# Adapter-conditioned linear layers with a left mixing matrix over 32 pairs

A Trainium2 kernel in raw Bass, and a series of changes to it. Each change is traced through the code, then its result is given.

Setup folds the two dense layers into `FH` and `FL` and writes a table of adapter rows to `v_table`, from which GpSimd gathers one block per pair into `VP`. For each of `NP = 32` pairs TensorE runs `main` into one of three Y banks, `lr1` into one of two U banks, `lr2` on top of the Y bank and, for all pairs but the last, `left` into one of two Z banks; the last pair's left product goes to the `LASTB` banks. ScalarE copies the input and the intermediate results to a rounded high half (`xh`, `uh`, `yh`, `mh`) and VectorE subtracts to get the low half (`xl`, `ul`, `yl`, `ml`). SyncE loads inputs and stores from the three-slot buffer `OUT`. Each producing step raises its own counting semaphore, and consumers and slot reuse wait on counts derived from the pair index.

## The inputs

The reference program's inputs, by name, type and shape:

~~~text
x: float32 [64, 64, 512]
itok_B_1_198: int32 [64]
itok_B_0_7: int32 [64]
itok_B_0_6: int32 [64]
itok_B_0_3: int32 [64]
L0_cond_weights: float32 [200, 64, 64]
L1_cond_weights: float32 [8, 64, 64]
L2_cond_W: float32 [512, 512]
L2_cond_A: float32 [8, 16, 512]
L2_cond_Bm: float32 [8, 512, 16]
L2_cond_scalings: float32 [8]
L3_cond_W_base: float32 [512, 512]
L3_cond_Wt: float32 [512, 512]
L3_cond_A: float32 [4, 16, 512]
L3_cond_B_w: float32 [4, 512, 16]
L3_cond_Wp: float32 [512, 512]
L3_cond_scaling: float32 [4]
~~~

## The kernel

This version passes the check below.

~~~python
from contextlib import ExitStack
import concourse.bass as bass
from concourse import mybir
F32 = mybir.dt.float32
F32R = mybir.dt.float32r
I32 = mybir.dt.int32
ALU = mybir.AluOpType
ACT = mybir.ActivationFunctionType
ET = mybir.EngineType
NP = 32
KC = 4
NX = 4
NS = 4
NTA = 4
NV = 8
NM = 4
NY = 4
NO = 3
NU = 2
WARM = 5
QB = 4
NQ = NP // QB
VL = 4
CL_POOL = (0, 3)
A3T, B2T, B3T, A2T = 0, 256, 768, 1024
WA_COLS = 1536
ID, MB, MK, SC2, SC3, I2 = 0, 128, 130, 134, 135, 136
CC_COLS = 200
VROWS = 576
RG = 4
def build(nc, xT, wa, cc, w2, wbt, wt, wpt, w0t, w1, ivec, ireg, out):
    vd = nc.dram_tensor("v_table", (2 * VROWS, 512), F32).ap()
    vdh, vdl = vd[0:VROWS], vd[VROWS:2 * VROWS]
    with ExitStack() as ctx:
        def sb(name, shape, dt=F32):
            return ctx.enter_context(nc.sbuf_tensor(name, shape, dt))
        def sem(name):
            return ctx.enter_context(nc.semaphore(name))
        X = sb("X", [128, NX, 2, KC, 128])
        XS = sb("XS", [128, NS, KC, 256], F32R)
        FH = sb("FH", [128, KC, 512], F32R)
        FL = sb("FL", [128, KC, 512], F32R)
        TA2 = sb("TA2", [128, 8, 8, 16], F32R)
        TE = sb("TE", [128, 4, 8, 16], F32R)
        TAP = sb("TAP", [128, NTA, 8, 64], F32R)
        VP = sb("VP", [128, NV, 512], F32R)
        G3S = VP[:, :, :].rearrange("p (k h) n -> p k h n", h=2)
        BD0 = sb("BD0", [128, 2 * QB, 128])
        BD1 = sb("BD1", [128, 2 * QB, 128])
        W1I = sb("W1I", [128, 8, 64])
        MS = sb("MS", [128, NM, 2, 128], F32R)
        YS = sb("YS", [128, NY, 2, 512], F32R)
        W2S = YS
        OUT = sb("OUT", [128, NO, 2, 512])
        WPT = OUT[:, 0:2, :, :].rearrange("p a b n -> p (a b) n")
        B2S = sb("B2S", [128, KC, 2, 128], F32R)
        B3S = sb("B3S", [128, KC, 2, 64], F32R)
        A3S = sb("A3S", [128, KC, 2, 64], F32R)
        CU = sb("CU", [128, NU, 256])
        DU = sb("DU", [128, NU, 256])
        UU = sb("UU", [128, NU, 128])
        US = sb("US", [128, NU, 2, 128], F32R)
        WA = sb("WA", [128, WA_COLS])
        CC = sb("CC", [128, CC_COLS])
        W2 = sb("W2", [128, KC, 512])
        G3 = sb("G3", [128, KC, 512])
        WT = sb("WT", [128, KC, 512])
        T = WT
        W1R = sb("W1R", [128, 8, 64])
        PT = sb("PT", [128, KC, 2, 64])
        PTS = sb("PTS", [128, KC, 2, 64], F32R)
        HB = sb("HB", [128, 128], F32R)
        BPM = sb("BPM", [128, 4, 128], F32R)
        T3 = sb("T3", [128, 2, 512])
        BC = T3[:, 0, :]
        V3T = sb("V3T", [128, 2, 512], F32R)
        V2U = sb("V2U", [128, 512])
        PST = V2U
        WPS = sb("WPS", [128, KC, 2, 512], F32R)
        VTS = WPS
        IV = sb("IV", [128, 65], I32)
        IX = sb("IX", [128, 32], I32)
        IR = sb("IR", [1, 256], I32)
        bank = {n: ctx.enter_context(nc.psum_tensor(n, [128, 512], F32))
                for n in ("Y0", "Y1", "Y2", "Z0", "Z1", "U0", "U1", "M")}
        FB = [bank[n] for n in ("Y0", "Y1", "Z0", "Z1")]
        V2B, PB, V3B, BPB, PSB = bank["Y2"], bank["U0"], bank["U1"], bank["M"], bank["M"]
        CB = [bank[n] for n in ("U0", "U1", "M", "Y2")]
        BASEB, BTB = bank["U0"], bank["U1"]
        LASTB = [bank[f"Y{(NP - 3) % 3}"], bank[f"Y{(NP - 2) % 3}"]]
        def yb(i):
            return bank[f"Y{i % 3}"]
        def zb(i):
            return bank[f"Z{i % 2}"]
        def ub(i):
            return bank[f"U{i % 2}"]
        def f32(ap):
            return ap.bitcast(F32)
        def wa_k(at, n, k):
            return WA[:, at + n * k:at + n * (k + 1)]
        def ta2(h):
            return TA2[:, :, :, :].rearrange("p a (k h) r -> p h k a r", h=2)[:, h]
        def te(h):
            return TE[:, :, :, :].rearrange("p e (k h) r -> p h k e r", h=2)[:, h]
        def columns(h):
            return slice(256 * h, 256 * h + 256)
        sc2, sc3 = CC[:, SC2:SC2 + 1], CC[:, SC3:SC3 + 1]
        a2v = WA[:, A2T:A2T + 512].rearrange("p (k a r) -> p k a r", k=KC, a=8)
        b2v = WA[:, B2T:B2T + 512].rearrange("p (k n) -> p k n", k=KC)
        a3v = WA[:, A3T:A3T + 256].rearrange("p (k n) -> p k n", k=KC)
        b3v = WA[:, B3T:B3T + 256].rearrange("p (k n) -> p k n", k=KC)
        ptb = PB[:, 0:256].rearrange("p (k n) -> p k n", k=KC)
        btb = BTB[:, 0:256].rearrange("p (k e r) -> p k e r", k=KC, e=4)
        dma_ir, dma_iv, dma_cc, dma_wa, dma_a2t, dma_w1, dma_vt = (
            sem(f"dma_{n}") for n in ("ir", "iv", "cc", "wa", "a2t", "w1", "vt"))
        dma_w2 = [sem(f"dma_w2_{k}") for k in range(KC)]
        dma_wbt = [sem(f"dma_wbt_{k}") for k in range(KC)]
        dma_wt = [sem(f"dma_wt_{k}") for k in range(KC)]
        dma_wpt = [sem(f"dma_wpt_{k}") for k in range(KC)]
        dma_x = [sem(f"dma_x{s}") for s in range(NX)]
        dma_out = [sem(f"dma_out{s}") for s in range(NO)]
        dma_v = [sem(f"dma_v{s}") for s in range(NV)]
        dma_bd = [sem(f"dma_bd{s}") for s in range(2)]
        pe_warm, pe_ps, pe_p, pe_v3, pe_bp, pe_v2, pe_c, pe_base, pe_f, pe_bt = (
            sem(f"pe_{n}") for n in ("warm", "ps", "p", "v3", "bp", "v2", "c", "base", "f", "bt"))
        pe_m, pe_lr1, pe_main, pe_lr2, pe_left, pe_last = (
            sem(f"pe_{n}") for n in ("m", "lr1", "main", "lr2", "left", "last"))
        act_w2h, act_g3h, act_b2h, act_b3h, act_a3h, act_wth, act_pst, act_wph, act_pt, act_v3x, act_bph, act_v3h = (
            sem(f"act_{n}") for n in ("w2h", "g3h", "b2h", "b3h", "a3h", "wth", "pst", "wph", "pt", "v3x", "bph", "v3h"))
        act_a2h, act_v2u, act_ch, act_bc, act_fh, act_bth = (
            sem(f"act_{n}") for n in ("a2h", "v2u", "ch", "bc", "fh", "bth"))
        act_xh, act_mh, act_cu, act_uh, act_yh, act_out, act_last = (
            sem(f"act_{n}") for n in ("xh", "mh", "cu", "uh", "yh", "out", "last"))
        dve_zero, dve_g2, dve_g3, dve_g3h, dve_w2l, dve_g3l, dve_b2l, dve_b3l, dve_ix = (
            sem(f"dve_{n}") for n in ("zero", "g2", "g3", "g3h", "w2l", "g3l", "b2l", "b3l", "ix"))
        dve_wpl, dve_ptl, dve_v3a, dve_bpl, dve_bpm, dve_v3l, dve_a2l, dve_t, dve_cl = (
            sem(f"dve_{n}") for n in ("wpl", "ptl", "v3a", "bpl", "bpm", "v3l", "a2l", "t", "cl"))
        dve_fl, dve_btl, dve_w1i, dve_a3l, dve_wtl = (sem(f"dve_{n}") for n in ("fl", "btl", "w1i", "a3l", "wtl"))
        dve_xl, dve_tap, dve_ml, dve_du, dve_uu, dve_ul, dve_yl, dve_out = (
            sem(f"dve_{n}") for n in ("xl", "tap", "ml", "du", "uu", "ul", "yl", "out"))
        pool_zero, pool_cl, pool_bd = (sem(f"pool_{n}") for n in ("zero", "cl", "bd"))
        def wait_cl(eng, e):
            if e in CL_POOL:
                eng.wait_ge(pool_cl, CL_POOL.index(e) + 1)
            else:
                eng.wait_ge(dve_cl, e + 1 - sum(j < e for j in CL_POOL))
        def wait_out_slot(eng, g):
            if g >= NO:
                eng.wait_ge(dma_out[g % NO], 16 * (g // NO))
        I0R, I1R, IAR, IER = 0, 64, 128, 192
        def table_rows(eng_t, off, count, most):
            return nc.values_load_multi_w_load_instructions(
                IR[0:1, off:off + count], engines=[eng_t], min_val=0, max_val=most,
                skip_runtime_bounds_check_because="rows of the adapter tables, by the reference")[1]
        block = ctx.enter_context(nc.Block())
        @block.sync
        def _(sp):
            def load_x(g):
                if g >= NX:
                    sp.wait_ge(dve_xl, 2 * (g - NX) + 2)
                sp.dma_start(X[:, g % NX, :, :, :], xT[g]).then_inc(dma_x[g % NX], 16)
            def load_w2(k):
                sp.dma_start(W2[:, k, :], w2[:, k, :]).then_inc(dma_w2[k], 16)
            def load_g3(k):
                sp.dma_start(G3[:, k, :], wbt[:, k, :]).then_inc(dma_wbt[k], 16)
            sp.dma_start(CC[:, :], cc).then_inc(dma_cc, 16)
            load_w2(0)
            load_w2(1)
            load_g3(1)
            sp.dma_start(WA[:, 0:A2T], wa[:, 0:A2T]).then_inc(dma_wa, 16)
            for k in range(KC):
                sp.dma_start(WT[:, k, :], wt[:, k, :]).then_inc(dma_wt[k], 16)
            for k in range(KC):
                sp.dma_start(WPT[:, k, :], wpt[:, k, :]).then_inc(dma_wpt[k], 16)
            rows = {}
            def load_rows(q):
                a = table_rows(ET.SP, I0R + 2 * QB * q, 2 * QB, 199)
                b = table_rows(ET.SP, I1R + 2 * QB * q, 2 * QB, 7)
                for j in range(2 * QB):
                    rows[2 * QB * q + j] = (a[j], b[j])
            def load_w0(i):
                if i >= 2 * QB:
                    sp.wait_ge(pe_m, i - 2 * QB + 1)
                for b in range(2):
                    h = slice(64 * b, 64 * b + 64)
                    sp.dma_start(BD0[h, i % (2 * QB), h],
                                 w0t[bass.DynSlice(rows[2 * i + b][0], 1), :, :].rearrange("o r n -> (o r) n")
                                 ).then_inc(dma_bd[(i // QB) % 2], 16)
            def load_w1(i):
                for b in range(2):
                    h = slice(64 * b, 64 * b + 64)
                    sp.dma_start(BD1[h, i % (2 * QB), h],
                                 W1I[h, bass.DynSlice(rows[2 * i + b][1], 1), :].rearrange("p o n -> p (o n)")
                                 ).then_inc(dma_bd[(i // QB) % 2], 16)
            for k in range(2, KC):
                load_g3(k)
                load_w2(k)
            for h in range(2):
                sp.dma_start(W1R[64 * h:64 * h + 64, :, :], w1).then_inc(dma_w1, 16)
            load_x(0)
            sp.dma_start(WA[:, A2T:WA_COLS], wa[:, A2T:WA_COLS]).then_inc(dma_a2t, 16)
            load_x(1)
            sp.wait_ge(dma_ir, 16)
            sp.wait_ge(pool_zero, 1)
            load_rows(0)
            for i in range(QB):
                load_w0(i)
            sp.wait_ge(dve_w1i, 1)
            for i in range(QB):
                load_w1(i)
            sp.wait_ge(dve_v3l, 1)
            sp.dma_start(vd.rearrange("(h r) n -> r h n", h=2)[512:576], f32(V3T[0:64, :, :])).then_inc(dma_vt, 16)
            for e in range(4):
                sp.wait_ge(act_ch, e + 1)
                sp.dma_start(vdh[128 * e:128 * e + 128], f32(VTS[:, e, 0, :])).then_inc(dma_vt, 16)
            for e in (0, 1, 2, 3):
                wait_cl(sp, e)
                sp.dma_start(vdl[128 * e:128 * e + 128], f32(VTS[:, e, 1, :])).then_inc(dma_vt, 16)
            for g in range(2, NX):
                load_x(g)
            load_rows(1)
            for i in range(QB, 2 * QB):
                load_w0(i)
                load_w1(i)
            for g in range(NP // 2 - 2):
                if g + NX < NP // 2:
                    load_x(g + NX)
                if g + QB < NP // 2:
                    if g % 2 == 0:
                        load_rows(g // 2 + 2)
                    for i in (2 * g + 2 * QB, 2 * g + 2 * QB + 1):
                        load_w0(i)
                        load_w1(i)
                sp.wait_ge(act_out, 2 * g + 2)
                sp.dma_start(out[256 * g:256 * g + 256, :].rearrange("(j p) n -> p j n", p=128),
                             OUT[:, g % NO, :, :]).then_inc(dma_out[g % NO], 16)
            for i in range(NP - 4, NP - 2):
                sp.wait_ge(act_out, i + 1)
                sp.dma_start(out[128 * i:128 * i + 128, :], OUT[:, (i // 2) % NO, i % 2, :]
                             ).then_inc(dma_out[(i // 2) % NO], 16)
            i, slot = NP - 2, (NP // 2 - 1) % NO
            sp.wait_ge(dve_out, 1)
            sp.dma_start(out[128 * i:128 * i + 128, :], OUT[:, slot, 0, :]).then_inc(dma_out[slot], 16)
            i = NP - 1
            sp.wait_ge(act_last, 1)
            sp.dma_start(out[128 * i:128 * i + 128, columns(0)], OUT[:, slot, 1, columns(0)]
                         ).then_inc(dma_out[slot], 16)
            for s in range(NO):
                parts = [2 if g == NP // 2 - 2 else 3 if g == NP // 2 - 1 else 1 for g in range(s, NP // 2, NO)]
                sp.wait_ge(dma_out[s], 16 * sum(parts))
        @block.tensor
        def _(pe):
            pe.wait_ge(dve_zero, 1)
            z = UU[:, :, :].rearrange("p a n -> p (a n)")
            for n in range(WARM):
                pe.matmul(V2B[:, 0:256], UU[:, 0, :], z, start=True, stop=True)
            pe.matmul(V2B[:, 0:128], UU[:, 0, :], z[:, 0:128], start=True, stop=True).then_inc(pe_warm, 1)
            def f_terms(k, l, r, c):
                return pe.matmul(FB[c][:, :], W2S[:, k, l, 128 * c:128 * c + 128], G3S[:, k, r, :],
                                 start=(k + l + r == 0), stop=(k == KC - 1 and r == 1))
            def f_high(k):
                if k == 0:
                    pe.wait_ge(dve_g3h, 1)
                else:
                    pe.wait_ge(act_g3h, k)
                    pe.wait_ge(act_w2h, k + 2)
                for c in (1, 2, 3, 0):
                    if k == 0 and c < 2:
                        pe.wait_ge(act_w2h, 2 - c)
                    f_terms(k, 0, 0, c)
            def f_low2(k):
                pe.wait_ge(dve_w2l, k + 1)
                for c in range(KC):
                    f_terms(k, 1, 0, c)
            def f_low3(k):
                pe.wait_ge(dve_g3l, k + 1)
                for c in range(KC):
                    f_terms(k, 0, 1, c)
            def v2(k):
                pe.wait_ge(dve_g3l, k + 1)
                for l, r in ((0, 0), (0, 1), (1, 0)):
                    last = pe.matmul(V2B[:, :], B2S[:, k, l, :], G3S[:, k, r, :],
                                     start=(k + l + r == 0), stop=(k == KC - 1 and l == 1))
                return last
            f_high(0)
            f_low3(0)
            f_low2(0)
            f_high(1)
            f_low2(1)
            f_low3(1)
            pe.wait_ge(dve_b2l, 1)
            pe.wait_ge(pe_warm, 1)
            v2(0)
            v2(1)
            pe.wait_ge(dve_a3l, 1)
            for k in range(KC):
                pe.wait_ge(dve_wtl, k + 1)
                for r, half in enumerate((FH, FL)):
                    last = pe.matmul(PSB[:, :], A3S[:, k, :, :].rearrange("p h n -> p (h n)"), half[:, k, :],
                                     start=(k + r == 0), stop=(k + r == KC))
            last.then_inc(pe_ps, 1)
            pe.wait_ge(dve_b3l, 1)
            for k in range(KC):
                pe.wait_ge(dve_wpl, k + 1)
                for r in range(2):
                    last = pe.matmul(V3B[:, :], B3S[:, k, :, :].rearrange("p h n -> p (h n)"), WPS[:, k, r, :],
                                     start=(k + r == 0), stop=(k + r == KC))
            last.then_inc(pe_v3, 1)
            pe.wait_ge(act_pst, 1)
            pe.wait_ge(dma_cc, 16)
            for c in range(KC):
                last = pe.matmul(ptb[:, c, :], PST[:, 128 * c:128 * c + 128], CC[:, I2:I2 + 64],
                                 start=True, stop=True)
            last.then_inc(pe_p, 1)
            f_high(2)
            f_low2(2)
            f_low3(2)
            pe.wait_ge(act_pt, 2)
            pe.wait_ge(dma_wa, 16)
            for k in range(KC):
                last = pe.matmul(BPB[:, 0:128], PT[:, k, :, :].rearrange("p o n -> p (o n)"), wa_k(B2T, 128, k),
                                 start=(k == 0), stop=(k == KC - 1))
            last.then_inc(pe_bp, 1)
            v2(2)
            v2(3).then_inc(pe_v2, 1)
            pe.wait_ge(dve_bpm, 1)
            pe.wait_ge(dve_v3l, 1)
            for e in range(4):
                if e == 3:
                    pe.wait_ge(act_v2u, 1)
                pe.matmul(CB[e][:, :], BPM[:, e, :], V3T[:, 0, :], start=True, stop=False)
                pe.matmul(CB[e][:, :], BPM[:, e, :], V3T[:, 1, :], start=False, stop=True).then_inc(pe_c, 1)
            pe.wait_ge(dve_ptl, 1)
            pe.wait_ge(dve_w2l, KC)
            pe.wait_ge(dve_t, 1)
            for k in range(KC):
                for r in range(2):
                    last = pe.matmul(BASEB[:, :], PTS[:, k, :, :].rearrange("p h n -> p (h n)"), W2S[:, k, r, :],
                                     start=(k + r == 0), stop=(k + r == KC))
            last.then_inc(pe_base, 1)
            for c in range(KC):
                f_terms(KC - 1, 0, 0, c)
                f_terms(KC - 1, 1, 0, c)
                f_terms(KC - 1, 0, 1, c).then_inc(pe_f, 1)
            pe.wait_ge(act_bc, 1)
            pe.wait_ge(dve_t, 2)
            for c in range(KC):
                last = pe.matmul(BTB[:, 64 * c:64 * c + 64], BC[:, 128 * c:128 * c + 128], CC[:, I2:I2 + 64],
                                 start=True, stop=True)
            last.then_inc(pe_bt, 1)
            def main(i):
                pe.wait_ge(dve_xl, i + 1)
                if i == 2:
                    pe.wait_ge(dve_t, 4)
                elif i >= 3:
                    pe.wait_ge(dve_yl, i - 2)
                for k in range(KC):
                    if i == 0:
                        pe.wait_ge(dve_fl, k + 1)
                    hi, lo = XS[:, i % NS, k, 0:128], XS[:, i % NS, k, 128:256]
                    pe.matmul(yb(i)[:, :], hi, FH[:, k, :], start=(k == 0), stop=False)
                    pe.matmul(yb(i)[:, :], hi, FL[:, k, :], start=False, stop=False)
                    last = pe.matmul(yb(i)[:, :], lo, FH[:, k, :], start=False, stop=False)
                last.then_inc(pe_main, 1)
            def m(j):
                pe.wait_ge(pool_bd, 2 * j // QB + 1)
                if j == 0:
                    pe.wait_ge(dve_t, 3)
                else:
                    pe.wait_ge(dve_ml, j)
                for b in range(2):
                    s = (2 * j + b) % (2 * QB)
                    pe.matmul(bank["M"][:, 128 * b:128 * b + 128], BD0[:, s, :], BD1[:, s, :],
                              start=True, stop=True).then_inc(pe_m, 1)
            def lr1(i):
                pe.wait_ge(dve_xl, i + 1)
                pe.wait_ge(dve_tap, i + 1)
                if i >= 2:
                    pe.wait_ge(dve_du, i - 1)
                for k in range(KC):
                    last = pe.matmul(ub(i)[:, 0:256],
                                     TAP[:, i % NTA, 2 * k:2 * k + 2, :].rearrange("p h n -> p (h n)"),
                                     XS[:, i % NS, k, :], start=(k == 0), stop=(k == KC - 1))
                last.then_inc(pe_lr1, 1)
            def lr2(i):
                pe.wait_ge(dve_ul, i + 1)
                pe.wait_ge(dma_v[i % NV], 16 * (i // NV + 1))
                pe.matmul(yb(i)[:, :], US[:, i % NU, 0, :], VP[:, i % NV, :], start=False, stop=False)
                pe.matmul(yb(i)[:, :], US[:, i % NU, 1, :], VP[:, i % NV, :], start=False, stop=True
                          ).then_inc(pe_lr2, 1)
            def left_terms(o, i, c):
                mh, ml = MS[:, i % NM, 0, :], MS[:, i % NM, 1, :]
                pe.matmul(o, mh, YS[:, i % NY, 0, c], start=True, stop=False)
                pe.matmul(o, mh, YS[:, i % NY, 1, c], start=False, stop=False)
                return pe.matmul(o, ml, YS[:, i % NY, 0, c], start=False, stop=True)
            def left(i):
                pe.wait_ge(dve_yl, i + 1)
                pe.wait_ge(dve_ml, i // 2 + 1)
                if i >= 2:
                    pe.wait_ge(act_out, i - 1)
                left_terms(zb(i)[:, :], i, slice(0, 512)).then_inc(pe_left, 1)
            main(0)
            m(0)
            main(1)
            lr1(0)
            lr1(1)
            main(2)
            lr2(0)
            lr1(2)
            lr2(1)
            lr1(3)
            m(1)
            for i in range(3, NP - 1):
                main(i)
                lr2(i - 1)
                lr1(i + 1)
                if i % 2 and i > 3:
                    m(i // 2)
                left(i - 3)
            lr2(NP - 2)
            m(NP // 2 - 1)
            left(NP - 4)
            main(NP - 1)
            lr2(NP - 1)
            left(NP - 3)
            left(NP - 2)
            pe.wait_ge(dve_yl, NP)
            for h in range(2):
                left_terms(LASTB[h][:, 0:256], NP - 1, columns(h)).then_inc(pe_last, 1)
        @block.scalar
        def _(act):
            def copy(out_, in_):
                return act.activation(out_, in_, ACT.Copy)
            def xh(i):
                g = i // 2
                act.wait_ge(dma_x[g % NX], 16 * (g // NX + 1))
                if i >= NS:
                    act.wait_ge(pe_main, i - NS + 1)
                    act.wait_ge(pe_lr1, i - NS + 1)
                copy(XS[:, i % NS, :, 0:128], X[:, g % NX, i % 2, :, :]).then_inc(act_xh, 1)
            def cu(i):
                act.wait_ge(pe_lr1, i + 1)
                if i >= NU:
                    act.wait_ge(dve_du, i - NU + 1)
                copy(CU[0:64, i % NU, :], ub(i)[64:128, 0:256])
                copy(CU[64:128, i % NU, :], ub(i)[0:64, 0:256]).then_inc(act_cu, 1)
            def uh(i):
                act.wait_ge(dve_uu, i + 1)
                if i >= NU:
                    act.wait_ge(pe_lr2, i - NU + 1)
                for b in range(2):
                    c = slice(64 * b, 64 * b + 64)
                    last = act.activation(US[:, i % NU, 0, c], UU[:, i % NU, c], ACT.Copy,
                                          scale=CC[:, MB + b:MB + b + 1])
                last.then_inc(act_uh, 1)
            def mh(j):
                act.wait_ge(pe_m, 2 * j + 2)
                if 2 * j >= NM:
                    act.wait_ge(pe_left, 2 * j - NM + 2)
                s = 2 * j % NM
                copy(MS[:, s:s + 2, 0, :], bank["M"][:, 0:256].rearrange("p (b n) -> p b n", b=2)).then_inc(act_mh, 1)
            def yh(i):
                act.wait_ge(pe_lr2, i + 1)
                if i >= NY:
                    act.wait_ge(pe_left, i - NY + 1)
                copy(YS[:, i % NY, 0, :], yb(i)[:, :]).then_inc(act_yh, 1)
            def out_copy(i):
                act.wait_ge(pe_left, i + 1)
                wait_out_slot(act, i // 2)
                copy(OUT[:, (i // 2) % NO, i % 2, :], zb(i)[:, :]).then_inc(act_out, 1)
            def w2h(k):
                act.wait_ge(dve_g2, k + 1)
                copy(W2S[:, k, 0, :], W2[:, k, :]).then_inc(act_w2h, 1)
            def g3h(k):
                act.wait_ge(dve_g3, k + 1)
                copy(G3S[:, k, 0, :], G3[:, k, :]).then_inc(act_g3h, 1)
            def ch(e):
                act.wait_ge(dve_t, e + 1)
                copy(VTS[:, e, 0, :], T[:, e, :]).then_inc(act_ch, 1)
            def fh(c):
                act.wait_ge(pe_f, c + 1)
                copy(FH[:, c, :], FB[c][:, :]).then_inc(act_fh, 1)
            act.dma_start(G3[:, 0, :], wbt[:, 0, :]).then_inc(dma_wbt[0], 16)
            act.wait_ge(dma_w2[0], 16)
            copy(W2S[:, 0, 0, 128:512], W2[:, 0, 128:512]).then_inc(act_w2h, 1)
            act.wait_ge(dve_g2, 1)
            copy(W2S[:, 0, 0, 0:128], W2[:, 0, 0:128]).then_inc(act_w2h, 1)
            w2h(1)
            g3h(1)
            act.wait_ge(dma_wa, 16)
            copy(B2S[:, :, 0, :], b2v).then_inc(act_b2h, 1)
            copy(A3S[:, :, 0, :], a3v).then_inc(act_a3h, 1)
            copy(B3S[:, :, 0, :], b3v).then_inc(act_b3h, 1)
            for k in range(KC):
                act.wait_ge(dma_wt[k], 16)
                copy(FH[:, k, :], WT[:, k, :]).then_inc(act_wth, 1)
            for k in range(KC):
                act.wait_ge(dma_wpt[k], 16)
                copy(WPS[:, k, 0, :], WPT[:, k, :]).then_inc(act_wph, 1)
            act.wait_ge(pe_ps, 1)
            copy(PST[:, :], PSB[:, :]).then_inc(act_pst, 1)
            g3h(2)
            w2h(2)
            act.wait_ge(pe_v3, 1)
            copy(T3[0:64, 0, :], V3B[64:128, :])
            copy(T3[64:128, 0, :], V3B[0:64, :]).then_inc(act_v3x, 1)
            act.wait_ge(pe_p, 1)
            copy(PTS[:, :, 0, :], ptb).then_inc(act_pt, 1)
            copy(PT[:, :, :, :], ptb.rearrange("p k (o n) -> p k o n", o=1).broadcast_to([128, KC, 2, 64])
                 ).then_inc(act_pt, 1)
            g3h(3)
            act.wait_ge(dma_cc, 16)
            act.wait_ge(dve_v3a, 1)
            act.activation(V3T[:, 0, :], T3[:, 1, :], ACT.Copy, scale=sc3).then_inc(act_v3h, 1)
            w2h(3)
            act.wait_ge(pe_bp, 1)
            copy(HB[:, :], BPB[:, 0:128]).then_inc(act_bph, 1)
            act.wait_ge(dma_a2t, 16)
            copy(ta2(0), a2v).then_inc(act_a2h, 1)
            act.wait_ge(pe_v2, 1)
            act.activation(V2U[:, :], V2B[:, :], ACT.Copy, scale=sc2).then_inc(act_v2u, 1)
            xh(0)
            ch(0)
            ch(1)
            ch(2)
            ch(3)
            act.wait_ge(pe_base, 1)
            copy(BC[:, :], BASEB[:, :]).then_inc(act_bc, 1)
            for c in range(KC):
                fh(c)
            act.wait_ge(pe_bt, 1)
            copy(te(0), btb).then_inc(act_bth, 1)
            xh(1)
            mh(0)
            xh(2)
            cu(0)
            cu(1)
            uh(0)
            uh(1)
            xh(3)
            yh(0)
            xh(4)
            yh(1)
            cu(2)
            xh(5)
            uh(2)
            for i in range(3, NP):
                cu(i)
                if i % 2 == 0:
                    mh(i // 2 - 1)
                if i > 3:
                    out_copy(i - 4)
                uh(i)
                if i + 3 < NP:
                    xh(i + 3)
                yh(i - 1)
            mh(NP // 2 - 1)
            out_copy(NP - 4)
            yh(NP - 1)
            out_copy(NP - 3)
            slot = (NP // 2 - 1) % NO
            act.wait_ge(pe_last, 1)
            wait_out_slot(act, NP // 2 - 1)
            copy(OUT[:, slot, 1, columns(0)], LASTB[0][:, 0:256]).then_inc(act_last, 1)
            act.wait_ge(dve_out, 2)
            act.dma_start(out[128 * (NP - 1):128 * NP, columns(1)], OUT[:, slot, 1, columns(1)]
                          ).then_inc(dma_out[slot], 16)
        @block.vector
        def _(dve):
            rows = {}
            def load_rows(g):
                a = table_rows(ET.DVE, IAR + 2 * RG * g, 2 * RG, 7)
                e = table_rows(ET.DVE, IER + 2 * RG * g, 2 * RG, 3)
                for b in range(2 * RG):
                    rows[2 * RG * g + b] = (a[b], e[b])
            def minus(dst, src, high):
                return dve.tensor_tensor(dst, src, f32(high), ALU.subtract)
            def xl(i):
                dve.wait_ge(act_xh, i + 1)
                minus(XS[:, i % NS, :, 128:256], X[:, (i // 2) % NX, i % 2, :, :],
                      XS[:, i % NS, :, 0:128]).then_inc(dve_xl, 1)
            def tap(i):
                if i >= NTA:
                    dve.wait_ge(pe_lr1, i - NTA + 1)
                if i == 0:
                    dve.wait_ge(dve_btl, 1)
                    dve.wait_ge(dve_a2l, 1)
                for b in range(2):
                    a, e = rows[2 * i + b]
                    c = 32 * b
                    dve.tensor_copy(TAP[:, i % NTA, :, c:c + 16],
                                    TA2[:, bass.DynSlice(a, 1), :, :].rearrange("p o k r -> p (o k) r"))
                    last = dve.tensor_copy(TAP[:, i % NTA, :, c + 16:c + 32],
                                           TE[:, bass.DynSlice(e, 1), :, :].rearrange("p o k r -> p (o k) r"))
                last.then_inc(dve_tap, 1)
            def du(i):
                dve.wait_ge(act_cu, i + 1)
                if i >= NU:
                    dve.wait_ge(dve_uu, i - NU + 1)
                dve.tensor_tensor(DU[:, i % NU, :], ub(i)[:, 0:256], CU[:, i % NU, :], ALU.add).then_inc(dve_du, 1)
            def uu(i):
                dve.wait_ge(dve_du, i + 1)
                if i == 0:
                    dve.wait_ge(pe_warm, 1)
                if i >= NU:
                    dve.wait_ge(act_uh, i - NU + 1)
                    dve.wait_ge(dve_ul, i - NU + 1)
                d = DU[:, i % NU, :]
                dve.tensor_tensor(UU[:, i % NU, :], d[:, 0:128], d[:, 128:256], ALU.add).then_inc(dve_uu, 1)
            def ul(i):
                dve.wait_ge(act_uh, i + 1)
                for b in range(2):
                    c = slice(64 * b, 64 * b + 64)
                    last = dve.scalar_tensor_tensor(out=US[:, i % NU, 1, c], in0=UU[:, i % NU, c],
                                                    scalar=CC[:, MB + b:MB + b + 1],
                                                    in1=f32(US[:, i % NU, 0, c]), op0=ALU.mult, op1=ALU.subtract)
                last.then_inc(dve_ul, 1)
            def ml(j):
                dve.wait_ge(act_mh, j + 1)
                s = 2 * j % NM
                minus(MS[:, s:s + 2, 1, :], bank["M"][:, 0:256].rearrange("p (b n) -> p b n", b=2),
                      MS[:, s:s + 2, 0, :]).then_inc(dve_ml, 1)
            def yl(i):
                dve.wait_ge(act_yh, i + 1)
                minus(YS[:, i % NY, 1, :], yb(i)[:, :], YS[:, i % NY, 0, :]).then_inc(dve_yl, 1)
            def g2(k):
                d = W2[:, k, 128 * k:128 * k + 128]
                dve.wait_ge(dma_w2[k], 16)
                dve.tensor_tensor(d, d, CC[:, ID:ID + 128], ALU.add).then_inc(dve_g2, 1)
            def g3(k):
                d = G3[:, k, 128 * k:128 * k + 128]
                dve.wait_ge(dma_wbt[k], 16)
                dve.tensor_tensor(d, d, CC[:, ID:ID + 128], ALU.add).then_inc(dve_g3, 1)
            def w2l(k):
                dve.wait_ge(act_w2h, k + 2)
                minus(W2S[:, k, 1, :], W2[:, k, :], W2S[:, k, 0, :]).then_inc(dve_w2l, 1)
            def g3l(k):
                if k == 0:
                    dve.wait_ge(dve_g3h, 1)
                else:
                    dve.wait_ge(act_g3h, k)
                minus(G3S[:, k, 1, :], G3[:, k, :], G3S[:, k, 0, :]).then_inc(dve_g3l, 1)
            def t(e):
                dve.wait_ge(pe_c, e + 1)
                if e == 0:
                    dve.wait_ge(act_v2u, 1)
                dve.scalar_tensor_tensor(out=T[:, e, :], in0=CB[e][:, :], scalar=sc2, in1=V2U[:, :],
                                         op0=ALU.mult, op1=ALU.add).then_inc(dve_t, 1)
            def cl(e):
                dve.wait_ge(act_ch, e + 1)
                minus(VTS[:, e, 1, :], T[:, e, :], VTS[:, e, 0, :]).then_inc(dve_cl, 1)
            def fl(c):
                dve.wait_ge(act_fh, c + 1)
                minus(FL[:, c, :], FB[c][:, :], FH[:, c, :]).then_inc(dve_fl, 1)
            dve.memset(UU[:, :, :], 0.0).then_inc(dve_zero, 1)
            dve.wait_ge(dma_cc, 16)
            g3(0)
            dve.wait_ge(dve_g3, 1)
            dve.tensor_copy(G3S[:, 0, 0, :], G3[:, 0, :]).then_inc(dve_g3h, 1)
            g2(0)
            g3l(0)
            w2l(0)
            g2(1)
            g3(1)
            w2l(1)
            g3l(1)
            dve.wait_ge(act_b2h, 1)
            minus(B2S[:, :, 1, :], b2v, B2S[:, :, 0, :]).then_inc(dve_b2l, 1)
            dve.wait_ge(act_a3h, 1)
            minus(A3S[:, :, 1, :], a3v, A3S[:, :, 0, :]).then_inc(dve_a3l, 1)
            dve.wait_ge(act_b3h, 1)
            minus(B3S[:, :, 1, :], b3v, B3S[:, :, 0, :]).then_inc(dve_b3l, 1)
            dve.wait_ge(dma_iv, 16)
            dve.tensor_scalar(IX[:, :], IV[:, 0:32], 16.0, None, ALU.mult)
            dve.tensor_scalar(IV[:, 32:64], IV[:, 32:64], 128.0, None, ALU.mult).then_inc(dve_ix, 1)
            dve.wait_ge(dve_ix, 1)
            dve.tensor_tensor(IX[:, :], IX[:, :], IV[:, 32:64], ALU.add).then_inc(dve_ix, 1)
            dve.wait_ge(dve_ix, 2)
            dve.tensor_tensor(IX[:, :], IX[:, :], IV[:, 64:65].broadcast_to([128, 32]), ALU.add
                              ).then_inc(dve_ix, 1)
            for k in range(KC):
                dve.wait_ge(act_wth, k + 1)
                minus(FL[:, k, :], WT[:, k, :], FH[:, k, :]).then_inc(dve_wtl, 1)
            for k in range(KC):
                dve.wait_ge(act_wph, k + 1)
                minus(WPS[:, k, 1, :], WPT[:, k, :], WPS[:, k, 0, :]).then_inc(dve_wpl, 1)
            g3(2)
            g2(2)
            g3(3)
            g3l(2)
            w2l(2)
            g2(3)
            dve.wait_ge(dma_w1, 32)
            dve.tensor_tensor(W1I[:, :, :], W1R[:, :, :],
                              CC[:, I2:I2 + 64].rearrange("p (o n) -> p o n", o=1).broadcast_to([128, 8, 64]),
                              ALU.add).then_inc(dve_w1i, 1)
            dve.wait_ge(act_v3x, 1)
            dve.tensor_tensor(T3[:, 1, :], V3B[:, :], T3[:, 0, :], ALU.add).then_inc(dve_v3a, 1)
            g3l(3)
            dve.wait_ge(act_pt, 2)
            minus(PTS[:, :, 1, :], PT[:, :, 0, :], PTS[:, :, 0, :]).then_inc(dve_ptl, 1)
            dve.wait_ge(act_v3h, 1)
            dve.scalar_tensor_tensor(out=V3T[:, 1, :], in0=T3[:, 1, :], scalar=sc3, in1=f32(V3T[:, 0, :]),
                                     op0=ALU.mult, op1=ALU.subtract).then_inc(dve_v3l, 1)
            dve.wait_ge(act_bph, 1)
            minus(HB[64:128, :], BPB[64:128, 0:128], HB[64:128, :]).then_inc(dve_bpl, 1)
            dve.wait_ge(dve_bpl, 1)
            dve.tensor_tensor(BPM[:, :, :], f32(HB[:, :]).rearrange("p (o n) -> p o n", o=1).broadcast_to([128, 4, 128]),
                              CC[:, MK:MK + 4].rearrange("p (e o) -> p e o", o=1).broadcast_to([128, 4, 128]),
                              ALU.mult).then_inc(dve_bpm, 1)
            w2l(3)
            t(0)
            t(1)
            t(2)
            t(3)
            cl(1)
            cl(2)
            xl(0)
            for c in range(KC):
                fl(c)
            dve.wait_ge(act_bth, 1)
            minus(te(1), btb, te(0)).then_inc(dve_btl, 1)
            xl(1)
            dve.wait_ge(act_a2h, 1)
            minus(ta2(1), a2v, ta2(0)).then_inc(dve_a2l, 1)
            dve.wait_ge(dma_ir, 16)
            load_rows(0)
            tap(0)
            tap(1)
            xl(2)
            tap(2)
            ml(0)
            tap(3)
            load_rows(1)
            du(0)
            uu(0)
            du(1)
            uu(1)
            ul(0)
            ul(1)
            tap(4)
            xl(3)
            yl(0)
            xl(4)
            yl(1)
            du(2)
            uu(2)
            xl(5)
            ul(2)
            for i in range(3, NP):
                du(i)
                uu(i)
                if i % 2 == 0:
                    ml(i // 2 - 1)
                ul(i)
                if i + 2 < NP:
                    if (i + 2) % RG == 0:
                        load_rows((i + 2) // RG)
                    tap(i + 2)
                if i + 3 < NP:
                    xl(i + 3)
                yl(i - 1)
            ml(NP // 2 - 1)
            yl(NP - 1)
            i = NP - 2
            dve.wait_ge(pe_left, i + 1)
            wait_out_slot(dve, i // 2)
            dve.tensor_copy(OUT[:, (i // 2) % NO, 0, :], zb(i)[:, :]).then_inc(dve_out, 1)
            dve.wait_ge(pe_last, 2)
            dve.tensor_copy(OUT[:, (i // 2) % NO, 1, columns(1)], LASTB[1][:, 0:256]).then_inc(dve_out, 1)
        @block.gpsimd
        def _(pool):
            def gather_v(i):
                if i >= VL:
                    pool.wait_ge(pe_lr2, i - VL + 1)
                pool.indirect_dma_start(out=f32(VP[:, i % NV, :]), out_offset=None, in_=vd,
                                        in_offset=bass.IndirectOffsetOnAxis(ap=IX[:, i:i + 1], axis=0)
                                        ).then_inc(dma_v[i % NV], 16)
            def diagonals(q):
                pool.wait_ge(dma_bd[q % 2], 16 * 4 * QB * (q // 2 + 1))
                r = slice(QB * (q % 2), QB * (q % 2) + QB)
                pool.tensor_tensor(BD0[:, r, :], BD0[:, r, :],
                                   CC[:, ID:ID + 128].rearrange("p (o n) -> p o n", o=1).broadcast_to([128, QB, 128]),
                                   ALU.add).then_inc(pool_bd, 1)
            def cl(e):
                pool.wait_ge(act_ch, e + 1)
                pool.tensor_tensor(VTS[:, e, 1, :], T[:, e, :], f32(VTS[:, e, 0, :]), ALU.subtract).then_inc(pool_cl, 1)
            pool.dma_start(IR[:, :], ireg).then_inc(dma_ir, 16)
            pool.dma_start(IV[:, :], ivec).then_inc(dma_iv, 16)
            pool.memset(BD0[:, :, :], 0.0)
            pool.memset(BD1[:, :, :], 0.0).then_inc(pool_zero, 1)
            pool.wait_ge(dma_cc, 16)
            cl(CL_POOL[0])
            pool.wait_ge(dve_xl, 1)
            cl(CL_POOL[1])
            diagonals(0)
            pool.wait_ge(dve_ix, 3)
            pool.wait_ge(dma_vt, 16 * 9)
            pool.wait_ge(pe_f, KC)
            for i in range(VL):
                gather_v(i)
            diagonals(1)
            for i in range(VL, NP):
                if i % QB == 1 and i // QB >= 2:
                    diagonals(i // QB)
                gather_v(i)
def kernel(x, itok_B_1_198, itok_B_0_7, itok_B_0_6, itok_B_0_3, L0_cond_weights, L1_cond_weights,
           L2_cond_W, L2_cond_A, L2_cond_Bm, L2_cond_scalings, L3_cond_W_base, L3_cond_Wt, L3_cond_A,
           L3_cond_B_w, L3_cond_Wp, L3_cond_scaling):
    import numpy as np
    import concourse.bacc as bacc
    from concourse.bass_utils import run_bass_kernel_spmd
    f = lambda a: np.asarray(a)
    x = f(x)
    i0, i1, ia, ie = (f(a) for a in (itok_B_1_198, itok_B_0_7, itok_B_0_6, itok_B_0_3))
    def chunks(m):
        n = m.shape[1]
        return m.reshape(4, 128, n).transpose(1, 0, 2).reshape(128, 4 * n)
    a2, b2, a3, b3 = f(L2_cond_A), f(L2_cond_Bm), f(L3_cond_A), f(L3_cond_B_w)
    wa = np.concatenate([
        chunks(a3.transpose(2, 0, 1).reshape(512, 64)),
        chunks(b2.transpose(1, 0, 2).reshape(512, 128)),
        chunks(b3.transpose(1, 0, 2).reshape(512, 64)),
        chunks(a2.transpose(2, 0, 1).reshape(512, 128))], axis=1)
    p = np.arange(128)
    masks = ((p // 32) % 2)[:, None] == np.arange(2)[None, :]
    mk = ((p // 16) % 4)[:, None] == np.arange(4)[None, :]
    sc2 = np.repeat(f(L2_cond_scalings), 16)[:, None]
    sc3 = np.concatenate([np.repeat(f(L3_cond_scaling), 16)] * 2)[:, None]
    eye = np.eye(64, dtype=np.float32)
    cc = np.concatenate([np.eye(128, dtype=np.float32), masks.astype(np.float32), mk.astype(np.float32),
                         sc2, sc3, np.concatenate([eye, eye])], axis=1)
    xT = x.reshape(4096, 512).T.reshape(4, 128, 16, 2, 128).transpose(2, 1, 3, 0, 4)
    layer = (p // 16) % 2
    icon = ((p // 64) * VROWS + layer * 512 + p % 16)[:, None].astype(np.int32)
    two, zero = (np.repeat(v.reshape(32, 2).T, 16, axis=0).reshape(2, 16, 32) for v in (ie, np.zeros_like(ie)))
    one = np.repeat(ia.reshape(32, 2).T, 16, axis=0).reshape(2, 16, 32)
    ivec = np.concatenate([
        np.concatenate([np.stack([one, two], axis=1).reshape(64, 32)] * 2),
        np.concatenate([np.stack([two, zero], axis=1).reshape(64, 32)] * 2),
        icon], axis=1)
    ireg = np.concatenate([i0, i1, ia, ie])[None, :]
    arrays = {
        "xT": xT, "wa": wa, "cc": cc,
        "w2": chunks(f(L2_cond_W)), "wbt": chunks(f(L3_cond_W_base).T),
        "wt": chunks(f(L3_cond_Wt)), "wpt": chunks(f(L3_cond_Wp).T),
        "w0t": f(L0_cond_weights).transpose(0, 2, 1),
        "w1": f(L1_cond_weights).transpose(1, 0, 2),
        "ivec": ivec, "ireg": ireg,
    }
    arrays = {n: np.ascontiguousarray(a) for n, a in arrays.items()}
    nc = bacc.Bacc("TRN2", target_bir_lowering=False, num_devices=1)
    ap = {n: nc.dram_tensor(n, a.shape, mybir.dt.from_np(a.dtype), kind="ExternalInput").ap()
          for n, a in arrays.items()}
    out = nc.dram_tensor("out", (64, 64, 512), F32, kind="ExternalOutput").ap()
    for n in ("w2", "wbt", "wt", "wpt"):
        ap[n] = ap[n].rearrange("p (k n) -> p k n", k=4)
    build(nc, **ap, out=out.rearrange("b c t -> (b c) t"))
    r = run_bass_kernel_spmd(nc, [arrays], core_ids=[0])
    return r.results[0]["out"]
~~~

## The check

Each version is built for the chip and then run in the instruction-level simulator with its race detector on. The run must end, and the outputs must be finite and agree with the reference within bounds. A version can fail by a data race (a PSUM bank conflict among them), a semaphore race, a deadlock, NaN or inf, wrong values, a read of memory that it has not written, or a refusal by the build. The simulator fills memory that was never written with NaN and refuses most reads of bytes that still belong to an earlier tile.

## Change 1, to the kernel above

~~~diff
--- before.py
+++ after.py
@@ -87,7 +87,8 @@
         V2B, PB, V3B, BPB, PSB = bank["Y2"], bank["U0"], bank["U1"], bank["M"], bank["M"]
         CB = [bank[n] for n in ("U0", "U1", "M", "Y2")]
         BASEB, BTB = bank["U0"], bank["U1"]
-        LASTB = [bank[f"Y{(NP - 3) % 3}"], bank[f"Y{(NP - 2) % 3}"]]
+        LASTY = [bank[f"Y{(NP - 1) % 3}"], bank[f"Y{(NP - 3) % 3}"]]
+        LASTB = [bank[f"Y{(NP - 2) % 3}"], bank["U0"]]
         def yb(i):
             return bank[f"Y{i % 3}"]
         def zb(i):
@@ -239,7 +240,7 @@
                 sp.dma_start(out[128 * i:128 * i + 128, :], OUT[:, (i // 2) % NO, i % 2, :]
                              ).then_inc(dma_out[(i // 2) % NO], 16)
             i, slot = NP - 2, (NP // 2 - 1) % NO
-            sp.wait_ge(dve_out, 1)
+            sp.wait_ge(act_out, i + 1)
             sp.dma_start(out[128 * i:128 * i + 128, :], OUT[:, slot, 0, :]).then_inc(dma_out[slot], 16)
             i = NP - 1
             sp.wait_ge(act_last, 1)
@@ -388,17 +389,15 @@
                 pe.matmul(yb(i)[:, :], US[:, i % NU, 0, :], VP[:, i % NV, :], start=False, stop=False)
                 pe.matmul(yb(i)[:, :], US[:, i % NU, 1, :], VP[:, i % NV, :], start=False, stop=True
                           ).then_inc(pe_lr2, 1)
-            def left_terms(o, i, c):
-                mh, ml = MS[:, i % NM, 0, :], MS[:, i % NM, 1, :]
-                pe.matmul(o, mh, YS[:, i % NY, 0, c], start=True, stop=False)
-                pe.matmul(o, mh, YS[:, i % NY, 1, c], start=False, stop=False)
-                return pe.matmul(o, ml, YS[:, i % NY, 0, c], start=False, stop=True)
             def left(i):
                 pe.wait_ge(dve_yl, i + 1)
                 pe.wait_ge(dve_ml, i // 2 + 1)
                 if i >= 2:
                     pe.wait_ge(act_out, i - 1)
-                left_terms(zb(i)[:, :], i, slice(0, 512)).then_inc(pe_left, 1)
+                mh, ml = MS[:, i % NM, 0, :], MS[:, i % NM, 1, :]
+                pe.matmul(zb(i)[:, :], mh, YS[:, i % NY, 0, :], start=True, stop=False)
+                pe.matmul(zb(i)[:, :], mh, YS[:, i % NY, 1, :], start=False, stop=False)
+                pe.matmul(zb(i)[:, :], ml, YS[:, i % NY, 0, :], start=False, stop=True).then_inc(pe_left, 1)
             main(0)
             m(0)
             main(1)
@@ -420,13 +419,31 @@
             lr2(NP - 2)
             m(NP // 2 - 1)
             left(NP - 4)
-            main(NP - 1)
-            lr2(NP - 1)
             left(NP - 3)
+            i = NP - 1
+            pe.wait_ge(dve_xl, NP)
+            for h in range(2):
+                o, c = LASTY[h][:, 0:256], columns(h)
+                pe.wait_ge(dve_yl, NP - 3 + h)
+                for k in range(KC):
+                    hi, lo = XS[:, i % NS, k, 0:128], XS[:, i % NS, k, 128:256]
+                    pe.matmul(o, hi, FH[:, k, c], start=(k == 0), stop=False)
+                    pe.matmul(o, hi, FL[:, k, c], start=False, stop=False)
+                    pe.matmul(o, lo, FH[:, k, c], start=False, stop=False)
+                if h == 0:
+                    pe.wait_ge(dve_ul, NP)
+                    pe.wait_ge(dma_v[i % NV], 16 * (i // NV + 1))
+                pe.matmul(o, US[:, i % NU, 0, :], VP[:, i % NV, c], start=False, stop=False)
+                pe.matmul(o, US[:, i % NU, 1, :], VP[:, i % NV, c], start=False, stop=True).then_inc(pe_lr2, 1)
             left(NP - 2)
-            pe.wait_ge(dve_yl, NP)
+            mh, ml = MS[:, i % NM, 0, :], MS[:, i % NM, 1, :]
             for h in range(2):
-                left_terms(LASTB[h][:, 0:256], NP - 1, columns(h)).then_inc(pe_last, 1)
+                o, c = LASTB[h][:, 0:256], columns(h)
+                pe.wait_ge(act_yh, NP + h)
+                pe.matmul(o, mh, YS[:, i % NY, 0, c], start=True, stop=False)
+                pe.matmul(o, ml, YS[:, i % NY, 0, c], start=False, stop=False)
+                pe.wait_ge(dve_yl, NP + h)
+                pe.matmul(o, mh, YS[:, i % NY, 1, c], start=False, stop=True).then_inc(pe_last, 1)
         @block.scalar
         def _(act):
             def copy(out_, in_):
@@ -556,13 +573,16 @@
                 yh(i - 1)
             mh(NP // 2 - 1)
             out_copy(NP - 4)
-            yh(NP - 1)
             out_copy(NP - 3)
+            i = NP - 1
+            for h in range(2):
+                act.wait_ge(pe_lr2, NP + h)
+                copy(YS[:, i % NY, 0, columns(h)], LASTY[h][:, 0:256]).then_inc(act_yh, 1)
+            out_copy(NP - 2)
             slot = (NP // 2 - 1) % NO
             act.wait_ge(pe_last, 1)
-            wait_out_slot(act, NP // 2 - 1)
             copy(OUT[:, slot, 1, columns(0)], LASTB[0][:, 0:256]).then_inc(act_last, 1)
-            act.wait_ge(dve_out, 2)
+            act.wait_ge(dve_out, 1)
             act.dma_start(out[128 * (NP - 1):128 * NP, columns(1)], OUT[:, slot, 1, columns(1)]
                           ).then_inc(dma_out[slot], 16)
         @block.vector
@@ -761,11 +781,11 @@
                     xl(i + 3)
                 yl(i - 1)
             ml(NP // 2 - 1)
-            yl(NP - 1)
-            i = NP - 2
-            dve.wait_ge(pe_left, i + 1)
+            i = NP - 1
+            for h in range(2):
+                dve.wait_ge(act_yh, NP + h)
+                minus(YS[:, i % NY, 1, columns(h)], LASTY[h][:, 0:256], YS[:, i % NY, 0, columns(h)]).then_inc(dve_yl, 1)
             wait_out_slot(dve, i // 2)
-            dve.tensor_copy(OUT[:, (i // 2) % NO, 0, :], zb(i)[:, :]).then_inc(dve_out, 1)
             dve.wait_ge(pe_last, 2)
             dve.tensor_copy(OUT[:, (i // 2) % NO, 1, columns(1)], LASTB[1][:, 0:256]).then_inc(dve_out, 1)
         @block.gpsimd
~~~

The change computes the last pair's `main`, `lr2` and left product in column halves through `LASTY` and `LASTB`, and moves `out_copy(NP - 2)` to ScalarE. Two things are to be checked: whether every bank in `LASTY` and `LASTB` has been read by its earlier readers before its new `start=True` matmul, and whether `pe_lr2`, `act_yh`, `dve_yl`, `act_out` and `dve_out` each reach the counts awaited.

With `NP = 32`, `LASTY` names Y1 and Y2, and `LASTB` names Y0 and U0. Y1 and Y2 were last read by `yl(28)` and `yl(29)`, each behind its `yh`; `pe.wait_ge(dve_yl, NP - 3 + h)` asks for 29, then 30. Y0 was last read by `yl(30)`, and `left(NP - 2)` waits for `dve_yl` 31. U0 was last read by `cu(30)` and `du(30)`; `pe.wait_ge(dve_ul, NP)` needs `ul(31)`, which follows `uh(31)`, `uu(31)` and 32 `du` increments, each behind its `cu`. All four banks are drained.

`pe_lr2`, `act_yh` and `dve_yl` each get 31 increments from pairs 0 to 30 and two from the halves, and the largest wait is 33. `act_out` gets 28 in the loop and three after it, the 31 that SyncE asks. `dve_out` gets one and is awaited at 1.

ScalarE's dropped waits are covered: `out_copy(NP - 3)` needs `pe_left` 30, past `left(27)` on YS slot 3, and `out_copy(NP - 2)` waits for OUT slot 0.

Verdict: it passes the check.

Result: the version passed the check.

## Change 2, on top of change 1

~~~diff
--- before.py
+++ after.py
@@ -87,8 +87,7 @@
         V2B, PB, V3B, BPB, PSB = bank["Y2"], bank["U0"], bank["U1"], bank["M"], bank["M"]
         CB = [bank[n] for n in ("U0", "U1", "M", "Y2")]
         BASEB, BTB = bank["U0"], bank["U1"]
-        LASTY = [bank[f"Y{(NP - 1) % 3}"], bank[f"Y{(NP - 3) % 3}"]]
-        LASTB = [bank[f"Y{(NP - 2) % 3}"], bank["U0"]]
+        LASTB = [bank[f"Y{(NP - 3) % 3}"], bank[f"Y{(NP - 2) % 3}"]]
         def yb(i):
             return bank[f"Y{i % 3}"]
         def zb(i):
@@ -420,22 +419,10 @@
             m(NP // 2 - 1)
             left(NP - 4)
             left(NP - 3)
+            main(NP - 1)
+            lr2(NP - 1)
+            left(NP - 2)
             i = NP - 1
-            pe.wait_ge(dve_xl, NP)
-            for h in range(2):
-                o, c = LASTY[h][:, 0:256], columns(h)
-                pe.wait_ge(dve_yl, NP - 3 + h)
-                for k in range(KC):
-                    hi, lo = XS[:, i % NS, k, 0:128], XS[:, i % NS, k, 128:256]
-                    pe.matmul(o, hi, FH[:, k, c], start=(k == 0), stop=False)
-                    pe.matmul(o, hi, FL[:, k, c], start=False, stop=False)
-                    pe.matmul(o, lo, FH[:, k, c], start=False, stop=False)
-                if h == 0:
-                    pe.wait_ge(dve_ul, NP)
-                    pe.wait_ge(dma_v[i % NV], 16 * (i // NV + 1))
-                pe.matmul(o, US[:, i % NU, 0, :], VP[:, i % NV, c], start=False, stop=False)
-                pe.matmul(o, US[:, i % NU, 1, :], VP[:, i % NV, c], start=False, stop=True).then_inc(pe_lr2, 1)
-            left(NP - 2)
             mh, ml = MS[:, i % NM, 0, :], MS[:, i % NM, 1, :]
             for h in range(2):
                 o, c = LASTB[h][:, 0:256], columns(h)
@@ -575,9 +562,9 @@
             out_copy(NP - 4)
             out_copy(NP - 3)
             i = NP - 1
+            act.wait_ge(pe_lr2, NP)
             for h in range(2):
-                act.wait_ge(pe_lr2, NP + h)
-                copy(YS[:, i % NY, 0, columns(h)], LASTY[h][:, 0:256]).then_inc(act_yh, 1)
+                copy(YS[:, i % NY, 0, columns(h)], yb(i)[:, columns(h)]).then_inc(act_yh, 1)
             out_copy(NP - 2)
             slot = (NP // 2 - 1) % NO
             act.wait_ge(pe_last, 1)
@@ -784,7 +771,7 @@
             i = NP - 1
             for h in range(2):
                 dve.wait_ge(act_yh, NP + h)
-                minus(YS[:, i % NY, 1, columns(h)], LASTY[h][:, 0:256], YS[:, i % NY, 0, columns(h)]).then_inc(dve_yl, 1)
+                minus(YS[:, i % NY, 1, columns(h)], yb(i)[:, columns(h)], YS[:, i % NY, 0, columns(h)]).then_inc(dve_yl, 1)
             wait_out_slot(dve, i // 2)
             dve.wait_ge(pe_last, 2)
             dve.tensor_copy(OUT[:, (i // 2) % NO, 1, columns(1)], LASTB[1][:, 0:256]).then_inc(dve_out, 1)
~~~

The change computes the last pair's `main` and `lr2` at full width in `yb(NP - 1)` again, keeps the split into `YS` by column halves, and redefines `LASTB`. Two things are to be checked: whether both `LASTB` banks are drained before the final matmuls start in them, and whether ScalarE's copy of `columns(1)` and VectorE's `minus` on `columns(0)` never access the bank `yb(i)` at once.

`LASTB` names Y2 and Y0. Their last readers are `yh(29)` and `yl(29)` for Y2, `yh(30)` and `yl(30)` for Y0. `left(NP - 2)` stands ahead of the final matmuls and waits for `dve_yl` 31, and each `yl(i)` waited for its `yh(i)`. Both banks are drained.

`yb(i)` for pair 31 is Y1, 512 fp32 columns, so both column halves lie in one 2 KiB bank. After `act.wait_ge(pe_lr2, NP)` ScalarE issues two copies from it: `columns(0)` brings `act_yh` to 32 and `columns(1)` brings it to 33.

VectorE's `dve.wait_ge(act_yh, NP + h)` with `h = 0` passes at 32, when only the first copy has completed. Its `minus` then reads Y1 on all 128 partitions while ScalarE's second copy may be reading the same bank. The Trainium skill, page "PSUM — Partial Sum Buffer", counts two reads by different engines in one bank and quadrant as a collision, disjoint columns included, with no hardware arbitration. These two reads of Y1 are unordered.

Verdict: it fails with a data race.

Result: the version failed with a data race.

~~~text
PsumBankConflict: PSUM bank conflict (core 0): DVE READ(Y1) and the earlier Activation READ(Y1) both use PSUM bank 1, partitions 0-31, and nothing orders them: the earlier instruction is Activation instruction #278 and engine DVE is only synchronized with Activation instructions through #277. Two engines may not access one 2048-byte PSUM bank within the same 32-partition quadrant at the same time, reads included and whether or not their bytes overlap (here partitions 0-127 on Activation and 0-127 on DVE): the bank is one single-ported RAM per partition and the hardware does not arbitrate. On trn2 the NEFF runs to completion and NRT reports TRAINIUM_NC_ERROR_TYPE_PSUM_COLLISION (NRT_EXEC_COMPLETED_WITH_ERR, code 1004), a colliding read can return corrupted data and a colliding Activation or DVE write is mostly dropped; measured for every pairing of a PE write, an Activation read or write and a DVE read or write in one block, clean across quadrants and across banks. Order the two with a semaphore wait, or put them on different banks. (neuron-cc's scheduler fences such pairs, in a pass concourse does not run; Tile serializes the accesses to each PSUM bank.)
[cut]
~~~

## Change 3, to the kernel above

~~~diff
--- before.py
+++ after.py
@@ -87,7 +87,8 @@
         V2B, PB, V3B, BPB, PSB = bank["Y2"], bank["U0"], bank["U1"], bank["M"], bank["M"]
         CB = [bank[n] for n in ("U0", "U1", "M", "Y2")]
         BASEB, BTB = bank["U0"], bank["U1"]
-        LASTB = [bank[f"Y{(NP - 3) % 3}"], bank[f"Y{(NP - 2) % 3}"]]
+        LASTY = [bank[f"Y{(NP - 1) % 3}"], bank[f"Y{(NP - 3) % 3}"]]
+        LASTB = [bank[f"Y{(NP - 2) % 3}"], bank["U0"]]
         def yb(i):
             return bank[f"Y{i % 3}"]
         def zb(i):
~~~

The change defines a list `LASTY` and points `LASTB` at the Y bank of pair `NP - 2` and at `U0`. Two things are to be checked: whether `yl(NP - 2)` has finished reading its Y bank before the first `LASTB` matmul overwrites it, and whether `cu(NP - 2)` and `du(NP - 2)` have finished reading `U0` before the second one does.

`LASTY` is a Python list and emits no instruction. `LASTB` now names Y0, the bank of pair 30, and U0. Y0 was last written by `lr2(30)` and last read by `yh(30)` and `yl(30)`, where `yl(30)` waits for `act_yh` 31. Ahead of the final loop stands `pe.wait_ge(dve_yl, NP)`, 32 increments from `yl(0)` to `yl(31)`, so `yl(30)` has completed before the first `start=True` in Y0.

U0 was last written by `lr1(30)`, since `lr1(31)` goes to U1. `du(30)` waits for `act_cu` 31, raised by the second copy of `cu(30)`; the Trainium skill, page "PSUM — Partial Sum Buffer", says ScalarE's queue is strict FIFO, which covers the first copy. `lr2(31)` waits for `dve_ul` 32; `ul(31)` needs `uh(31)`, that needs `uu(31)`, and that needs `dve_du` 32. U0 is therefore drained.

ScalarE then reads Y0 after `pe_last` 1 while TensorE fills U0, a different bank, and VectorE reads U0 after `pe_last` 2.

Verdict: it passes the check.

Result: the version passed the check.
